# A change to a kernel

A Trainium2 kernel in raw Bass. Each change is traced through the code before it is run; then its result is given, and at the end why.

## The inputs

The reference program's inputs, by name, type and shape:

~~~text
L0_attn_x: float32 [8, 512, 256]
L0_attn_qw: float32 [256, 256]
L0_attn_qb: float32 [256]
L0_attn_kw: float32 [256, 256]
L0_attn_vw: float32 [256, 256]
L0_attn_vb: float32 [256]
L0_attn_ow: float32 [256, 256]
L0_attn_ob: float32 [256]
L0_attn_lna_w: float32 [256]
L0_attn_lnb_w: float32 [256]
L0_attn_lnc_w: float32 [16]
L0_attn_lnd_w: float32 [16]
L0_attn_lqw: float32 [16, 16]
L0_attn_lqb: float32 [16]
L0_attn_lkw: float32 [16, 16]
L0_attn_lkb: float32 [16]
L0_attn_lvw: float32 [16, 16]
L0_attn_lvb: float32 [16]
L0_ffn_router_weight: float32 [32, 256]
L0_ffn_router_bias: float32 [32]
L0_ffn_gate_w: float32 [32, 128, 256]
L0_ffn_up_w: float32 [32, 128, 256]
L0_ffn_down_w: float32 [32, 256, 128]
L0_ffn_shared_gate_w: float32 [256, 256]
L0_ffn_shared_up_w: float32 [256, 256]
L0_ffn_shared_down_w: float32 [256, 256]
~~~

## The kernel

This version passes the check below. Parts that the changes do not touch are left out, as marked.

~~~python
from contextlib import ExitStack
import numpy as np
import concourse.bass as bass
from concourse import mybir
F32 = mybir.dt.float32
BF16 = mybir.dt.bfloat16
I32 = mybir.dt.int32
U16 = mybir.dt.uint16
U32 = mybir.dt.uint32
ALU = mybir.AluOpType
ACT = mybir.ActivationFunctionType
AX = mybir.AxisListType
P = 128
BATCH, CTX, D = 8, 512, 256
HEADS, HD = 16, 16
ROWS = 16
TOKENS = BATCH * CTX
TT = TOKENS // P
REST = (CTX - ROWS) // ROWS
E, I, TOPK = 32, 128, 4
GROUPS, GSIZE, TOPG = 4, 8, 2
PAIRS = TOKENS * TOPK
KC = D // P
EPS = 1e-5
MASKED = -1e30
ITERATIONS = 3
DIFF_LIMIT, DIFF_FACTOR = 0.01, 0.1
ROUTE_SCALE = 2.5
SLOT_TILES = 160
assert (PAIRS + E * (P - 1)) // P <= SLOT_TILES
GROUPS_OF_TILES = [(1, 9), (9, 17), (17, 25), (25, 32)]
POOL_GROUPS = [2, 3]
OUT_GROUPS = [(0, 1), (1, 9), (9, 17), (17, 25), (25, 28), (28, 30), (30, 32)]
LOADS = 8
CODE = 0x800
HOTS = 8
HOTBUFS = 4
CODED = 5
N_MASKS = 20
N_CONSTS = 26
STEPS = 12
WEIGHT_PARTS = 2 * TOPK + 2
SHARED_AT = [10, 11]
EXPERTS_AT = [s for s in range(STEPS) if s not in SHARED_AT]
NEXP = len(EXPERTS_AT)
BODIES = SLOT_TILES // NEXP
FIXED = BODIES - 2
LATE = TT - FIXED
SUMS_FIRST = 8
LATE_NAMED = 5
RING = 5
LAG = 3
EIDS = 12
assert LATE % 2 == 0 and NEXP == 2 * RING
ATT_STEPS = 4 + 6 * ITERATIONS - 1 + 3
LOGIT_STEPS = [4 + 6 * it + 2 for it in range(ITERATIONS)]
TILES_AT = [0, 0, 8, 8, 8, 7] + [0] * (ATT_STEPS - 6)
ROUTED_AT = 5
assert sum(TILES_AT) == TT - 1 and TILES_AT[ROUTED_AT]
ROOTS = [1, 1, GROUPS_OF_TILES[0], GROUPS_OF_TILES[1], HEADS, GROUPS_OF_TILES[2], GROUPS_OF_TILES[3],
         *[HEADS] * ITERATIONS, 1]
ROW_PARTS = [("lna", D), ("lnb", D), ("ob", D), ("lqb", HD), ("lkb", HD), ("lvb", HD), ("lnc", HD),
             ("lnd", HD), ("bias", E)]
ROW_AT = {}
for _name, _n in ROW_PARTS:
    ROW_AT[_name] = (sum(n for _, n in ROW_PARTS[:len(ROW_AT)]), _n)
ROW_LEN = sum(n for _, n in ROW_PARTS)
def wait_count(eng, sem, body, per_body, offset, loop_from=1):
    if isinstance(body, int):
        count = body * per_body + offset
        if per_body == STEPS:
            count -= max(0, body - FIXED) * (STEPS - NEXP)
        if count > 0:
            eng.wait_ge(sem, count)
    else:
        assert loop_from * per_body + offset > 0
        eng.wait_ge(sem, body * per_body + offset)
def used_parts(eng, slots, part):
    for body in range(FIXED, BODIES):
        with eng.If(slots > body * NEXP * P):
            part(body)
def late_loop(eng, parts, first):
    def turn_of(turn):
        for i in range(2):
            for part, offset in parts:
                if not isinstance(turn, int) or 0 <= 2 * turn + i + offset < LATE:
                    part(turn, i + offset)
# ... lines 88 to 94 left out
def build_program(nc, x, qkvo, gate_up, down, sh_gate_up, sh_down, router, rows, cols, local, out,
                  tokens_dram, pairs_dram):
    ctx = ExitStack()
    with ctx:
        def sb(name, shape, dt=F32):
            return ctx.enter_context(nc.sbuf_tensor(name, shape, dt))
        def sem(name):
            return ctx.enter_context(nc.semaphore(name))
        two_banks = [ctx.enter_context(nc.psum_tensor(f"two_banks{i}", [P, 2, 512], F32)) for i in range(4)]
        bank = [two_banks[i // 2][:, i % 2, :] for i in range(8)]
# ... lines 105 to 113 left out
        ident = sb("ident", [P, P])
# ... lines 115 to 125 left out
        eids = sb("eids", [1, BODIES, EIDS], I32)
        def row(name):
            a, n = ROW_AT[name]
            return row_sb[:, a:a + n]
# ... lines 130 to 132 left out
        def piece(k, n=1):
            return scratch[:, k * TT * E:(k + n) * TT * E]
# ... lines 135 to 150 left out
        loopb = sb("loopb", [P, 22 * D])
        def lb(k, n=1):
            return loopb[:, k * D:(k + n) * D]
# ... lines 154 to 192 left out
        blockw = lb(0, 3).rearrange("p (m h d) -> p m h d", m=6, d=HD)[:, 0:3]
        at_a, at_b, at_c = lb(3), lb(4), lb(5)
        at_d = lb(6)
        inT = lb(7, 2).rearrange("p (m c t) -> p m c t", m=2, c=KC)
        q_cur = lb(9).rearrange("p (c t) -> p c t", c=KC)
        at_T = lb(10).rearrange("p (c t) -> p c t", c=KC)
        att_out = lb(11, 3).rearrange("p (i n) -> p i n", i=3)
        prob = lb(14, 2)
        probT = lb(16, 2).rearrange("p (j t) -> p j t", j=4)
        keys = att_mem[:, 8 * D:16 * D].rearrange("p (c h t) -> p c h t", c=KC, t=P)
        vals = lb(18, 4).rearrange("p (g n) -> p g n", g=4)
        hst = sb("hst", [P, 6, HEADS])
        dsum = sb("dsum", [P, 4])
        stop_i = sb("stop_i", [P, 1], I32)
        ones_f = lb(0, 3)[:, 4 * P:5 * P]
        att_x_in = sem("att_x_in")
        x_in = [sem(f"x_in{g}") for g in range(len(GROUPS_OF_TILES))]
# ... lines 210 to 213 left out
        bias_added = sem("bias_added")
        var_ready = sem("var_ready")
        rstd_ready = sem("rstd_ready")
        norm_ready = sem("norm_ready")
        xn_ready = sem("xn_ready")
        xn_turned = sem("xn_turned")
        xnT_ready = sem("xnT_ready")
        logits_done = sem("logits_done")
        tok_stored = [sem(f"tok_stored{s}") for s in range(4)]
        att_ready = sem("att_ready")
        att_pe = sem("att_pe")
        att_exp = sem("att_exp")
        dve_seq = sem("dve_seq")
        pool_seq = sem("pool_seq")
        scores_done = sem("scores_done")
        hot_ready = sem("hot_ready")
        counts_done = sem("counts_done")
        places_ready = sem("places_ready")
        places_hot = sem("places_hot")
        pairs_hot = sem("pairs_hot")
        pairs_used = sem("pairs_used")
        rows_hot = sem("rows_hot")
        pairs_coded = sem("pairs_coded")
        codes_kept = sem("codes_kept")
        ecol_ready = sem("ecol_ready")
# ... lines 239 to 263 left out
        late_hid = sem("late_hid")
        late_hturned = sem("late_hturned")
        late_hT = sem("late_hT")
        late_down = sem("late_down")
        late_y = sem("late_y")
        late_added = sem("late_added")
        pairs_in = [sem(f"pairs_in{s}") for s in range(LOADS)]
        added = sem("added")
        tile_summed = sem("tile_summed")
        stored = sem("stored")
        turn_ps = [bank[0][:, 0:D].rearrange("p (c t) -> p c t", c=KC),
                   bank[1][:, 0:D].rearrange("p (c t) -> p c t", c=KC)]
        logit_ps = [bank[2], bank[3]]
        att_ps = bank[4:8]
        x_rest = x[:, ROWS:CTX, :].rearrange("b (q j) d -> b q (j d)", j=REST)
        out_rest = out[:, ROWS:CTX, :].rearrange("b (q j) d -> b q (j d)", j=REST)
        tok_tiles = tokens_dram.rearrange("(p t) d -> p t d", t=TT)
        pair_tiles = pairs_dram.rearrange("(p t k) d -> p t (k d)", t=TT, k=TOPK)
        tile_order = list(range(1, TT)) + [0]
        block = ctx.enter_context(nc.Block())
        @block.sync
        def _(sp):
            sp.dma_start(x_sb[:, 0, :], x[:, 0:ROWS, :]).then_inc(att_x_in, 16)
            sp.dma_start(row_sb[:, :], rows.to_broadcast([P, ROW_LEN])).then_inc(small_in, 16)
            sp.dma_start(rt_w[:, :, :], router).then_inc(small_in, 16)
            for g, (a, b) in enumerate(GROUPS_OF_TILES):
# ... lines 290 to 318 left out
            def store(a, b):
                if b == 1:
                    sp.dma_start(out[:, 0:ROWS, :], x_sb[:, 0, :]).then_inc(stored, 16)
                else:
                    sp.dma_start(out_rest[:, :, (a - 1) * D:(b - 1) * D],
                                 x_sb[:, a:b, :].rearrange("p j d -> p (j d)")).then_inc(stored, 16)
# ... lines 325 to 340 left out
            def const(ins):
                made[0] += 1
                ins.then_inc(consts_made, 1)
                pool.wait_ge(consts_made, made[0])
# ... lines 345 to 349 left out
            def inverse_root(what):
                rstds[0] += 1
                pool.wait_ge(var_ready, rstds[0])
                if what == HEADS:
                    pool.tensor_tensor(hst[:, 3, :], hst[:, 2, :], half[:, 0:HEADS], ALU.pow).then_inc(rstd_ready, 1)
                else:
                    a, b = (0, 1) if what == 1 else what
                    pool.tensor_tensor(rstd[:, a:b], var_e[:, a:b], half[:, a:b], ALU.pow).then_inc(rstd_ready, 1)
# ... lines 358 to 405 left out
            def gather(k, index):
                pool.indirect_dma_start(out=xg[:, k, :], out_offset=None, in_=tokens_dram,
                                        in_offset=bass.IndirectOffsetOnAxis(ap=index, axis=0)
                                        ).then_inc(gathered[k], 16)
            for k in range(RING):
                gather(k, tok_at[:, k:k + 1])
            def wait_before_dma(sem_, body, per_body, offset):
                wait_count(pool, sem_, body, per_body, offset)
                if not isinstance(body, int):
                    pool.sem_inc(pool_seq, 1)
            def scatter_rows(u, index):
                pool.indirect_dma_start(out=pairs_dram, out_offset=bass.IndirectOffsetOnAxis(ap=index, axis=0),
                                        in_=yb[u], in_offset=None, bounds_check=PAIRS - 1,
                                        oob_is_err=False).then_inc(scattered[u], 16)
            def scatter(body, u):
                back, column = divmod(u, NEXP)
                if column % RING == 0:
                    wait_before_dma(pairs_staged, body, 2, 2 * back + column // RING + 1)
                wait_before_dma(y_ready, body, STEPS, back * STEPS + EXPERTS_AT[column] + 1)
                scatter_rows(column, stage_s[:, column:column + 1])
            def body_of(body, first, last):
                for u, step in enumerate(EXPERTS_AT):
                    k = u % RING
                    if k == 0:
                        wait_before_dma(tokens_staged, body, 2, 1 + u // RING)
                    if not (last and u >= NEXP - RING):
                        wait_before_dma(x_turned, body, STEPS, step + 1)
                        gather(k, stage_g[:, u:u + 1])
                    if not (first and u < LAG):
                        scatter(body, u - LAG)
# ... lines 436 to 458 left out
            def late_input(turn, i):
                if isinstance(turn, int) and 2 * turn + i < LATE_NAMED:
                    return
                wait_count(pool, late_turned, turn, 2, i - 1, 2)
                src = late_x[:, 2 * turn + i, :] if isinstance(turn, int) else (
                    late_x[:, bass.ds(turn * 2 + i, 1), :].rearrange("p a d -> p (a d)"))
                pool.tensor_copy(xs[:, i % 2, :], src).then_inc(late_ready, 1)
            def late_gating(turn, i):
                wait_count(pool, late_gated, turn, 2, i + 1, 2)
                wait_count(pool, late_hturned, turn, 2, i - 1, 2)
                pool.tensor_tensor(late_h[:, i % 2], late_silu[:, i % 2], late_up[:, i % 2], ALU.mult
                                   ).then_inc(late_hid, 1)
            def late_add(turn, i):
                wait_count(pool, late_y, turn, 2, i + 1, 2)
                if isinstance(turn, int):
                    xt = x_sb[:, TT - LATE + 2 * turn + i, :]
                else:
                    xt = x_sb[:, bass.ds(turn * 2 + (TT - LATE + i), 1), :].rearrange("p a d -> p (a d)")
                pool.tensor_tensor(xt, xt, late_out[i % 2], ALU.add).then_inc(late_added, 1)
# ... lines 478 to 481 left out
        def _(act):
# ... lines 483 to 485 left out
            def normalise(n, t):
                if n >= 4:
                    act.wait_ge(tok_stored[n % 4], 16 * (n // 4))
                    act.wait_ge(xn_turned, n - 3)
                act.activation(xn[:, n % 4, :], x_sb[:, t, :], ACT.Identity, bias=shift[:, t:t + 1],
                               scale=rstd[:, t:t + 1]).then_inc(xn_ready, 1)
            def keep_turned(n):
                act.wait_ge(xn_turned, n + 1)
                if n >= 2:
                    act.wait_ge(logits_done, n - 1)
                act.activation(xnT[:, n % 2], turn_ps[n % 2], ACT.Copy).then_inc(xnT_ready, 1)
            def scores(a, b):
                for h in range(2):
                    lo, hi = max(a, 16 * h), min(b, 16 * h + 16)
                    if lo < hi:
                        act.activation(sc3[:, lo:hi, :], logit_ps[h][:, (lo - 16 * h) * E:(hi - 16 * h) * E]
                                       .rearrange("p (t e) -> p t e", e=E), ACT.Sigmoid).then_inc(scores_done, 1)
            def load_table(function):
                act.activation(table_out[:, :], half[:, 0:1], function)
            act.wait_ge(consts_made, 1)
            n = exps = 0
            for step, tiles in enumerate(TILES_AT):
# ... lines 508 to 525 left out
                if step + 1 in LOGIT_STEPS:
                    act.wait_ge(att_pe, step + 1)
                    act.activation(at_T[:, :, :].rearrange("p c t -> p (c t)"), att_ps[1][:, 0:D], ACT.Copy
                                   ).then_inc(att_ready, 1)
                if step - 1 in LOGIT_STEPS:
                    act.wait_ge(att_pe, step + 1)
                    act.activation(probT[:, :, :].rearrange("p j t -> p (j t)"), att_ps[3][:, :], ACT.Copy
                                   ).then_inc(att_ready, 1)
# ... lines 534 to 542 left out
            def code_pairs(i):
                for b in range(HOTBUFS):
                    act.wait_ge(rows_hot, i * HOTBUFS + b + 1)
                    for h in range(CODED):
                        if isinstance(i, int):
                            scale = code_f[:, b * HOTS + h:b * HOTS + h + 1]
                        else:
                            scale = code_f[:, bass.ds(i * (HOTBUFS * HOTS) + (b * HOTS + h), 1)]
                        ins = act.activation(hotr[b][:, :, h], hotr[b][:, :, h], ACT.Copy, scale=scale)
                    ins.then_inc(pairs_coded, 1)
# ... lines 553 to 555 left out
            def keep_x(body, step):
                wait_count(act, x_turned, body, STEPS, step + 1)
                wait_count(act, gu_done, body, STEPS, step - 1)
                act.activation(xT[:, step % 2], turn_ps[step % 2], ACT.Copy).then_inc(xT_ready, 1)
            def gate(body, step):
                wait_count(act, gu_done, body, STEPS, step + 1)
                wait_count(act, hid_ready, body, STEPS, step - 1)
                act.activation(silu[:, step % 2], bank[2 + step % 2][:, 0:I], ACT.Silu).then_inc(silu_done, 1)
            def stage_tokens(body, h):
                for k in range(RING):
                    wait_count(act, gathered[k], body, 16 * 2, 16 * h if not isinstance(body, int) or body else 0)
                at, first = h * RING, body * NEXP + h * RING
                act.activation(stage_g[:, at:at + RING], tok_at[:, bass.ds(first + RING, RING)], ACT.Copy
                               ).then_inc(tokens_staged, 1)
            def stage_pairs(body, h):
                for k in range(RING):
                    wait_count(act, scattered[h * RING + k], body, 16, 0)
                at, first = h * RING, body * NEXP + h * RING
                act.activation(stage_s[:, at:at + RING], pair_at[:, bass.ds(first, RING)], ACT.Copy
                               ).then_inc(pairs_staged, 1)
            def part(body):
                keep_x(body, 0)
                keep_x(body, 1)
                for step in range(NEXP):
                    gate(body, step)
                    if step + 2 < NEXP:
                        keep_x(body, step + 2)
                through(body)
            def through(body):
                for written in (xT_ready, silu_done):
                    wait_count(act, written, body + 1, STEPS, 0)
            def body_of(body, last):
                for step in range(STEPS):
                    gate(body, step)
                    if not (last and step + 2 >= STEPS):
                        keep_x(body, step + 2)
                    if step in (0, RING):
                        stage_pairs(body, step // RING)
                    if step == RING - 3 and not (isinstance(body, int) and body == 0):
                        stage_tokens(body, 1)
                    if step == NEXP - 3 and not last:
                        stage_tokens(body + 1, 0)
# ... lines 598 to 610 left out
            def late_keep_x(turn, i):
                wait_count(act, late_turned, turn, 2, i + 1, 2)
                wait_count(act, late_gu, turn, 2, i - 1, 2)
                act.activation(xT[:, i % 2], turn_ps[i % 2], ACT.Copy).then_inc(late_xT, 1)
            def late_gate(turn, i):
                wait_count(act, late_gu, turn, 2, i + 1, 2)
                wait_count(act, late_hid, turn, 2, i - 1, 2)
                gu = bank[2 + i % 2][:, :].rearrange("p (m k i) -> p m k i", m=2, k=2)
                act.activation(late_silu[:, i % 2].rearrange("p (m i) -> p m i", m=2), gu[:, :, 0, :], ACT.Silu)
                act.activation(late_up[:, i % 2].rearrange("p (m i) -> p m i", m=2), gu[:, :, 1, :], ACT.Copy
                               ).then_inc(late_gated, 1)
            def late_keep_hid(turn, i):
                wait_count(act, late_hturned, turn, 2, i + 1, 2)
                wait_count(act, late_down, turn, 2, i - 1, 2)
                act.activation(late_hidT[:, i % 2].rearrange("p m t -> p (m t)"), bank[4 + i % 2][:, 0:2 * P], ACT.Copy
                               ).then_inc(late_hT, 1)
            def late_keep_y(turn, i):
                wait_count(act, late_down, turn, 2, i + 1, 2)
                wait_count(act, late_added, turn, 2, i - 1, 2)
                act.activation(late_out[i % 2], bank[6 + i % 2][:, 0:D], ACT.Copy).then_inc(late_y, 1)
            act.wait_ge(experts_done, 3)
            late_loop(act, [(late_gate, 0), (late_keep_x, 1), (late_keep_hid, -1), (late_keep_y, -2)],
                      first=lambda: late_keep_x(0, 0))
        @block.tensor
        def _(pe):
            pe.wait_ge(consts_made, 3)
            pe.wait_ge(small_in, 32)
            def turn(n):
                pe.wait_ge(xn_ready, n + 1)
                if n >= 2:
                    pe.wait_ge(xnT_ready, n - 1)
                for c in range(KC):
                    ins = pe.transpose(turn_ps[n % 2][:, c, :], xn[:, n % 4, c * P:(c + 1) * P], ident[:, :])
                ins.then_inc(xn_turned, 1)
            def logits(n, t):
                pe.wait_ge(xnT_ready, n + 1)
                o = logit_ps[t // 16][:, (t % 16) * E:(t % 16 + 1) * E]
                for c in range(KC):
                    ins = pe.matmul(o, xnT[:, n % 2, c, :], rt_w[:, c, :], start=(c == 0), stop=(c == KC - 1),
                                    skip_group_check=True)
                ins.then_inc(logits_done, 1)
            step, turned = [0], [0]
            def after_dve():
                for _ in range(TILES_AT[step[0]]):
                    n = turned[0]
                    turn(n)
                    if n:
                        logits(n - 1, tile_order[n - 1])
                    turned[0] += 1
                if step[0] == ROUTED_AT:
                    logits(TT - 2, tile_order[TT - 2])
                step[0] += 1
                pe.wait_ge(att_ready, step[0])
            after_dve()
            pe.wait_ge(attw_in, 48)
            for m, src in enumerate((at_a, at_b)):
                for c in range(KC):
                    ins = pe.transpose(att_ps[0][:, (m * KC + c) * P:(m * KC + c + 1) * P],
                                       src[:, c * P:(c + 1) * P], ident[:, :])
            ins.then_inc(att_pe, 1)
            after_dve()
            for m, src in ((0, 0), (1, 1), (2, 1)):
                for c in range(KC):
                    for k in range(KC):
                        ins = pe.matmul(att_ps[1 + m][:, c * P:(c + 1) * P], w4[:, m, k, c * P:(c + 1) * P],
                                        inT[:, src, k, :], start=(k == 0), stop=(k == KC - 1))
            ins.then_inc(att_pe, 1)
            after_dve()
            for m, src in ((0, at_T), (1, at_d.rearrange("p (c t) -> p c t", c=KC))):
                for c in range(KC):
                    ins = pe.matmul(att_ps[m][:, c * P:(c + 1) * P], src[:, c, :],
                                    blockw[:, 1 + m].rearrange("p h d -> p (h d)"), start=True, stop=True)
            ins.then_inc(att_pe, 1)
            after_dve()
            for c in range(KC):
                ins = pe.transpose(att_ps[2][:, c * P:(c + 1) * P], at_a[:, c * P:(c + 1) * P], ident[:, :])
            for g in range(4):
                ins = pe.matmul(att_ps[(0, 3)[g // 2]][:, (g % 2) * D:(g % 2 + 1) * D],
                                spread[:, g].rearrange("p a t -> p (a t)"), at_b, start=True, stop=True)
            ins.then_inc(att_pe, 1)
            for it in range(ITERATIONS):
                after_dve()
                for c in range(KC):
                    ins = pe.matmul(att_ps[0][:, c * P:(c + 1) * P], q_cur[:, c, :],
                                    blockw[:, 0].rearrange("p h d -> p (h d)"), start=True, stop=True)
                ins.then_inc(att_pe, 1)
                after_dve()
                for c in range(KC):
                    ins = pe.transpose(att_ps[1][:, c * P:(c + 1) * P], at_a[:, c * P:(c + 1) * P], ident[:, :])
                ins.then_inc(att_pe, 1)
                after_dve()
                for g in range(4):
                    for c in range(KC):
                        ins = pe.matmul(att_ps[2][32 * g:32 * g + 32, c * D:(c + 1) * D],
                                        at_T[:, c, 32 * g:32 * g + 32],
                                        keys[:, c, :, 32 * g:32 * g + 32], start=True, stop=True)
                ins.then_inc(att_pe, 1)
                after_dve()
                for j in range(4):
                    ins = pe.transpose(att_ps[3][:, j * P:(j + 1) * P], prob[:, j * P:(j + 1) * P], ident[:, :])
                ins.then_inc(att_pe, 1)
                after_dve()
                for g in range(4):
                    for j in range(4):
                        ins = pe.matmul(att_ps[0][32 * g:32 * g + 32, 64 * j:64 * j + 64],
                                        probT[:, j, 32 * g:32 * g + 32], vals[:, g, 64 * j:64 * j + 64],
                                        start=True, stop=True)
                ins.then_inc(att_pe, 1)
                if it < ITERATIONS - 1:
                    after_dve()
                    for c in range(KC):
                        ins = pe.transpose(att_ps[1][:, c * P:(c + 1) * P],
                                           att_out[:, it, c * P:(c + 1) * P], ident[:, :])
                    ins.then_inc(att_pe, 1)
            after_dve()
            pe.matmul(att_ps[2][:, 0:1], ones_f[:, :], dsum[:, 0:1], start=True, stop=True).then_inc(att_pe, 1)
            after_dve()
            for c in range(KC):
                ins = pe.transpose(att_ps[1][:, c * P:(c + 1) * P], at_a[:, c * P:(c + 1) * P], ident[:, :])
            ins.then_inc(att_pe, 1)
            after_dve()
            for k in range(KC):
                ins = pe.matmul(att_ps[0][:, 0:D], at_T[:, k, :], w4[:, 3, k, :], start=(k == 0), stop=(k == KC - 1))
            ins.then_inc(att_pe, 1)
            assert step[0] == ATT_STEPS
            def pairs_before(a, b):
                for k in range(TOPK):
                    ins = pe.matmul(bank[4 + a // 16][:, (a % 16) * E:((b - 1) % 16 + 1) * E], lower[:, :],
                                    hot_b[:, k, a:b, :].rearrange("p t e -> p (t e)"),
                                    start=(k == 0), stop=(k == TOPK - 1), skip_group_check=True)
                return ins
            def pairs_of(a, b):
                at = (a + 1) % TT
                for h in range(2):
                    o = bank[6 + h].rearrange("p (e t) -> p e t", t=TT)[:, :, at:at + b - a]
                    for k in range(TOPK):
                        ins = pe.matmul(o, ones_b[:, :], hot_b[:, k, a:b, 16 * h:16 * h + 16].rearrange("p t e -> p e t"),
                                        start=(k == 0), stop=(k == TOPK - 1), skip_group_check=True)
                return ins
            pe.wait_ge(hot_ready, 1)
# ... lines 751 to 760 left out
            def codes(i, first=False, last=False):
                for b in range(HOTBUFS):
                    pe.wait_ge(pairs_hot, i * HOTBUFS + b + 1)
                    pe.wait_ge(pairs_coded, i * HOTBUFS + b + 1)
                    for h in range(HOTS):
                        ins = pe.matmul(bank[0][:, 0:SLOT_TILES], hotr[b][:, :, h], hotj[b][:, :, h],
                                        start=(first and b == h == 0),
                                        stop=(last and b == HOTBUFS - 1 and h == HOTS - 1))
                    ins.then_inc(pairs_used, 1)
# ... lines 770 to 792 left out
            def gate_up_of(body, step, eid):
                wait_count(pe, xT_ready, body, STEPS, step + 1)
                wait_count(pe, hid_ready, body, STEPS, step - 1)
                for c in range(KC):
                    if eid is None:
                        w = sgu_w[:, SHARED_AT.index(step), c, :]
                    else:
                        w = gu_w[:, bass.ds(eid, 1), c, :].rearrange("p a i -> p (a i)")
                    ins = pe.matmul(bank[2 + step % 2][:, 0:2 * I], xT[:, step % 2, c, :], w, start=(c == 0),
                                    stop=(c == KC - 1))
                ins.then_inc(gu_done, 1)
            def turn_hid(body, step):
                wait_count(pe, hid_ready, body, STEPS, step + 1)
                wait_count(pe, hidT_ready, body, STEPS, step - 1)
                pe.transpose(bank[4 + step % 2][:, 0:P], hid[:, step % 2], ident[:, :]).then_inc(hid_turned, 1)
            def down_of(body, step, eid):
                wait_count(pe, hidT_ready, body, STEPS, step + 1)
                wait_count(pe, y_ready, body, STEPS, step - 1)
                if eid is None:
                    w = sdn_w[:, SHARED_AT.index(step % STEPS), :]
                else:
                    w = dn_w[:, bass.ds(eid, 1), :].rearrange("p a d -> p (a d)")
                pe.matmul(bank[6 + step % 2][:, 0:D], hidT[:, step % 2], w, start=True, stop=True).then_inc(y_done, 1)
            def body_of(body, first, last, steps=STEPS):
                src = (eids[0:1, body, 0:NEXP] if isinstance(body, int)
# ... lines 818 to 836 left out
            def part(body):
                turn_x(body, 0)
                turn_x(body, 1)
                body_of(body, True, True, NEXP)
# ... lines 841 to 849 left out
            def late_turn(turn, i):
                if isinstance(turn, int):
                    src = late_x[:, 2 * turn + i, :]
                else:
                    src = xs[:, i % 2, :]
                    wait_count(pe, late_ready, turn, 2, i + 1 - LATE_NAMED, 2)
                wait_count(pe, late_xT, turn, 2, i - 1, 2)
                for c in range(KC):
                    ins = pe.transpose(turn_ps[i % 2][:, c, :], src[:, c * P:(c + 1) * P], ident[:, :])
                ins.then_inc(late_turned, 1)
            def late_gate_up(turn, i):
                wait_count(pe, late_xT, turn, 2, i + 1, 2)
                wait_count(pe, late_gated, turn, 2, i - 1, 2)
                for m in range(2):
                    for c in range(KC):
                        ins = pe.matmul(bank[2 + i % 2][:, m * 2 * I:(m + 1) * 2 * I], xT[:, i % 2, c, :],
                                        sgu_w[:, m, c, :], start=(c == 0), stop=(c == KC - 1))
                ins.then_inc(late_gu, 1)
            def late_turn_hid(turn, i):
                wait_count(pe, late_hid, turn, 2, i + 1, 2)
                wait_count(pe, late_hT, turn, 2, i - 1, 2)
                for m in range(2):
                    ins = pe.transpose(bank[4 + i % 2][:, m * P:(m + 1) * P], late_h[:, i % 2, m * P:(m + 1) * P],
                                       ident[:, :])
                ins.then_inc(late_hturned, 1)
            def late_down_of(turn, i):
                wait_count(pe, late_hT, turn, 2, i + 1, 2)
                wait_count(pe, late_y, turn, 2, i - 1, 2)
                for m in range(2):
                    ins = pe.matmul(bank[6 + i % 2][:, 0:D], late_hidT[:, i % 2, m, :], sdn_w[:, m, :],
                                    start=(m == 0), stop=(m == 1))
                ins.then_inc(late_down, 1)
# ... lines 882 to 886 left out
        def _(dve):
            done = [0]
            def seq(ins):
                done[0] += 1
                ins.then_inc(dve_seq, 1)
                dve.wait_ge(dve_seq, done[0])
            roots = [0]
            def root():
                roots[0] += 1
                dve.wait_ge(rstd_ready, roots[0])
            def ask_root(a, b):
                dve.tensor_scalar(var_e[:, a:b], mv[:, a:b, 1:2].rearrange("p t a -> p (t a)"), EPS, None, ALU.add
                                  ).then_inc(var_ready, 1)
            def shifts(a, b):
                root()
                dve.scalar_tensor_tensor(shift[:, a:b], mv[:, a:b, 0:1].rearrange("p t a -> p (t a)"), -1.0,
                                         rstd[:, a:b], ALU.mult, ALU.mult).then_inc(norm_ready, 1)
            def statistics(g):
                a, b = GROUPS_OF_TILES[g]
# ... lines 906 to 918 left out
            def route(a, b):
                n = b - a
                TG = n * GROUPS
                dve.wait_ge(scores_done, 3 if a == 0 else 2)
                dve.wait_ge(consts_made, N_CONSTS)
                sel_ab = sel[:, a * E:b * E]
# ... lines 925 to 931 left out
                seq(dve.tensor_tensor(lo, s8[:, :, 0:4], s8[:, :, 4:8], ALU.min))
                yield
                for level, width in enumerate((2, 1)):
                    h_new, h_min, l_max, l_new = [work[:, 1 + level, k * TG:(k + width) * TG].rearrange(
# ... lines 936 to 941 left out
                    hi, lo = h_new, l_new
                    yield
                def groups(k):
                    return small[:, k, 0:TG].rearrange("p (t g) -> p t g", g=GROUPS)
                gs, beats = groups(0), groups(1)
                seq(dve.tensor_tensor(small[:, 0, 0:TG], hi.rearrange("p n a -> p (n a)"),
                                      lo.rearrange("p n a -> p (n a)"), ALU.add))
                dve.tensor_copy(beats, iota_g[:, :].unsqueeze(1).to_broadcast([P, n, GROUPS]))
                wins = []
                for d in range(1, GROUPS):
                    c = groups(1 + d)[:, :, 0:GROUPS - d]
                    ins = dve.tensor_tensor(c, gs[:, :, 0:GROUPS - d], gs[:, :, d:GROUPS], ALU.is_ge)
                    wins.append(c)
                seq(ins)
                yield
                for d, c in enumerate(wins, 1):
                    seq(dve.tensor_tensor(beats[:, :, 0:GROUPS - d], beats[:, :, 0:GROUPS - d], c, ALU.add))
                    seq(dve.tensor_tensor(beats[:, :, d:GROUPS], beats[:, :, d:GROUPS], c, ALU.subtract))
                yield
                seq(dve.tensor_scalar(small[:, 5, 0:TG], small[:, 1, 0:TG], float(GROUPS - TOPG), None, ALU.is_ge))
                seq(dve.tensor_tensor(s8, s8, small[:, 5, 0:TG].unsqueeze(2).to_broadcast([P, TG, GSIZE]), ALU.mult))
                yield
                for t in range(a, b):
                    ins = dve.max(top8[:, t, :], sel3[:, t - a, :])
                    if t % 8 == 7:
                        yield
                seq(ins)
                for t in range(a, b):
                    ins = dve.max_index(idx8[:, t, :], top8[:, t, :], sel3[:, t - a, :])
                    if t % 8 == 7:
                        yield
                seq(ins)
                seq(dve.tensor_copy(idxf[:, a:b, :], idx8[:, a:b, 0:TOPK]))
                for k in range(TOPK):
                    ins = dve.tensor_tensor(hot_b[:, k, a:b], iota_e[:, :].unsqueeze(1).to_broadcast([P, n, E]),
                                            idxf[:, a:b, k:k + 1].to_broadcast([P, n, E]), ALU.is_equal)
                    if k == TOPK - 1:
                        ins.then_inc(hot_ready, 1)
                    yield
            others = route(1, TT)
            def fill(parts):
                for _ in range(parts):
                    next(others, None)
            pes, exps = [0], [0]
            def to_pe(ins):
                ins.then_inc(att_ready, 1)
            def from_pe():
                pes[0] += 1
                dve.wait_ge(att_pe, pes[0])
            def by_scalar():
                pes[0] += 1
            dve.wait_ge(att_x_in, 16)
            x0 = x_sb[:, 0, :]
            def centred(dst, src):
                seq(dve.bn_stats(stats[:, 0, :], src))
                seq(dve.bn_aggr(mv[:, 0, :], stats[:, 0, :]))
                ask_root(0, 1)
                root()
                seq(dve.tensor_scalar(dst, src, mv[:, 0, 0:1], rstd[:, 0:1], ALU.subtract, ALU.mult))
            centred(at_c, x0)
            centred(at_d, at_c)
            dve.wait_ge(small_in, 32)
# ... lines 1004 to 1033 left out
            def heads(ap):
                return ap.rearrange("p (h d) -> p h d", d=HD)
            def per_head(ap):
                return ap.unsqueeze(2).to_broadcast([P, HEADS, HD])
            def per_dim(ap):
                return ap.unsqueeze(1).to_broadcast([P, HEADS, HD])
            def head_norm(dst, ps, bias, weight, fill_wait):
                seq(dve.tensor_tensor(heads(at_c), heads(ps), per_dim(row(bias)), ALU.add))
                seq(dve.tensor_tensor(at_d, at_c, at_c, ALU.mult))
                seq(dve.tensor_reduce(hst[:, 0, :], heads(at_d), AX.X, ALU.add))
                dve.tensor_scalar(hst[:, 2, :], hst[:, 0, :], 1.0 / HD, EPS, ALU.mult, ALU.add).then_inc(var_ready, 1)
                fill_wait()
                root()
                seq(dve.tensor_tensor(heads(at_c), heads(at_c), per_head(hst[:, 3, :]), ALU.mult))
                return dve.tensor_tensor(heads(dst), heads(at_c), per_dim(row(weight)), ALU.mult)
            seq(dve.tensor_tensor(heads(at_b), heads(att_ps[1][:, 0:D]), per_dim(row("lvb")), ALU.add))
            to_pe(head_norm(at_a, att_ps[0][:, 0:D], "lkb", "lnd", lambda: statistics(2)))
            shifts(*GROUPS_OF_TILES[2])
            statistics(3)
            shifts(*GROUPS_OF_TILES[3])
            from_pe()
            for c in range(KC):
                dve.tensor_tensor(keys[:, c], att_ps[2][:, c * P:(c + 1) * P].unsqueeze(1).to_broadcast([P, HEADS // 2, P]),
                                  head_mask[:, :].unsqueeze(2).to_broadcast([P, HEADS // 2, P]), ALU.mult)
            for g in range(4):
                ps = att_ps[(0, 3)[g // 2]][:, (g % 2) * D:(g % 2 + 1) * D]
                ins = dve.tensor_tensor(vals[:, g].rearrange("p (j q d) -> p j q d", j=4, q=4),
                                        ps.rearrange("p (j q d) -> p j q d", j=4, q=4),
                                        quad_mask[:, :].unsqueeze(1).unsqueeze(3).to_broadcast([P, 4, 4, HD]), ALU.mult)
            to_pe(ins)
            prob3 = prob.rearrange("p (h k) -> p h k", k=32)
            def per_row(ap):
                return ap.unsqueeze(2).to_broadcast([P, HEADS, 32])
            for it in range(ITERATIONS):
                from_pe()
                to_pe(head_norm(at_a, att_ps[0][:, 0:D], "lqb", "lnc", lambda: fill(2 if it else 0)))
                by_scalar()
                fill(2)
                from_pe()
                seq(dve.tensor_tensor(prob3, att_ps[2][:, :].rearrange("p (h k) -> p h k", k=32),
                                      batch_mask[:, :, :].rearrange("p a k -> p (a k)").unsqueeze(1).to_broadcast([P, HEADS, 32]),
                                      ALU.add))
                seq(dve.tensor_reduce(hst[:, 0, :], prob3, AX.X, ALU.max))
                exps[0] += 2
                dve.tensor_tensor(prob3, prob3, per_row(hst[:, 0, :]), ALU.subtract).then_inc(att_exp, 1)
                dve.wait_ge(att_exp, exps[0])
                to_pe(dve.tensor_reduce(hst[:, 1, :], prob3, AX.X, ALU.add))
                by_scalar()
                fill(2)
                from_pe()
                seq(dve.reciprocal(hst[:, 4, :], hst[:, 1, :]))
                o = att_out[:, it, :]
                ins = dve.tensor_tensor(heads(o), heads(att_ps[0][:, 0:D]), per_head(hst[:, 4, :]), ALU.mult)
                if it < ITERATIONS - 1:
                    to_pe(ins)
                    fill(1)
                    from_pe()
                    to_pe(dve.tensor_tensor(q_cur[:, :, :].rearrange("p c t -> p (c t)"),
                                            q_cur[:, :, :].rearrange("p c t -> p (c t)"), att_ps[1][:, 0:D], ALU.add))
                    fill(1)
                else:
                    seq(ins)
            for _ in others:
                pass
            seq(dve.tensor_tensor(at_b, att_out[:, 1, :], att_out[:, 0, :], ALU.subtract))
            to_pe(dve.tensor_reduce(dsum[:, 0:1], at_b, AX.X, ALU.add, apply_absolute_value=True))
            from_pe()
            seq(dve.tensor_scalar(dsum[:, 1:2], att_ps[2][:, 0:1], 1.0 / (TOKENS * D), None, ALU.mult))
            seq(dve.tensor_scalar(dsum[:, 2:3], dsum[:, 1:2], DIFF_FACTOR, DIFF_LIMIT, ALU.mult, ALU.add))
            seq(dve.tensor_tensor(dsum[:, 3:4], dsum[:, 1:2], dsum[:, 2:3], ALU.is_lt))
            seq(dve.tensor_copy(stop_i[:, :], dsum[:, 3:4]))
            seq(dve.tensor_copy(at_a, att_out[:, 2, :]))
            to_pe(dve.copy_predicated(at_a, stop_i[:, 0:1].to_broadcast([P, D]), att_out[:, 1, :]))
            from_pe()
            to_pe(dve.tensor_copy(at_T[:, :, :].rearrange("p c t -> p (c t)"), att_ps[1][:, 0:D]))
            from_pe()
            seq(dve.tensor_tensor(at_a, x0, row("ob"), ALU.add))
            seq(dve.tensor_tensor(x0, att_ps[0][:, 0:D], at_a, ALU.add))
            seq(dve.bn_stats(stats[:, 0, :], x0))
            seq(dve.bn_aggr(mv[:, 0, :], stats[:, 0, :]))
            ask_root(0, 1)
            shifts(0, 1)
            rest, number, tiles, ends = (e_row[:, k, :] for k in range(4))
            counts = two_banks[3][:, :, :].rearrange("p h (e t) -> p (h e) t", t=TT)
            dve.memset(e_row[:, :, :], 0.0)
            resets_et = resets.rearrange("p (e t) -> p e t", t=TT)
            seq(dve.memset(resets, 1.0))
            dve.memset(resets_et[:, :, 0:1], 0.0)
            dve.wait_ge(counts_done, 1)
            seq(dve.tensor_reduce(rest, counts[:, :, 2:TT], AX.X, ALU.add))
            seq(dve.tensor_tensor(rest, rest, counts[:, :, 0:1].rearrange("p e a -> p (e a)"), ALU.add))
            for _ in route(0, 1):
# ... lines 1126 to 1131 left out
            seq(dve.scalar_tensor_tensor(number, counts[:, :, 1:2].rearrange("p e a -> p (e a)"), float(P - 1), rest,
                                         ALU.add, ALU.add))
            seq(dve.tensor_scalar(number, number, 2 * PAIRS - P, None, ALU.bitwise_and))
            seq(dve.tensor_copy(tiles, number))
            seq(dve.tensor_tensor_scan(ends, e_row[:, 6, :], tiles, 0.0, ALU.add, ALU.add))
            seq(dve.tensor_tensor(counts[:, :, 0:1].rearrange("p e a -> p (e a)"), ends, tiles, ALU.subtract))
            seq(dve.tensor_tensor_scan(before, resets, two_banks[3][:, :, :].rearrange("p h n -> p (h n)"), 0.0,
                                       ALU.mult, ALU.add))
            pos3 = pos.rearrange("p (t e) -> p t e", e=E)
            dve.wait_ge(counts_done, 3)
# ... lines 1142 to 1157 left out
            def hot_pairs(i, first=False):
                for b in range(HOTBUFS):
                    if not first:
                        dve.wait_ge(pairs_used, i * HOTBUFS + b - (HOTBUFS - 1))
                    def by(columns, h, n):
                        at = b * HOTS + h
                        columns = (columns[:, at:(b + 1) * HOTS] if first
                                   else columns[:, bass.ds(i * (HOTBUFS * HOTS) + at, HOTS - h)])
                        return columns.unsqueeze(1).to_broadcast([P, n, HOTS - h])
# ... lines 1167 to 1170 left out
                    dve.tensor_tensor(hotr[b][:, :, CODED:HOTS], hotr[b][:, :, CODED:HOTS], by(codes_b, CODED, P),
                                      ALU.mult).then_inc(pairs_hot, 1)
            hot_pairs(0, first=True)
            with dve.Fori(1, TT * TOPK // (HOTBUFS * HOTS)) as i:
# ... lines 1175 to 1190 left out
            dve.tensor_copy(eids[0:1, :, 0:NEXP], bank[1][0:1, 0:SLOT_TILES].rearrange("p (b n) -> p b n", n=NEXP)
                            ).then_inc(tables_ready, 1)
            dve.tensor_scalar(tok_at[:, :], pair_0, 2, None, ALU.arith_shift_right).then_inc(tables_ready, 1)
            sum4 = small[:, 6, 0:TT]
            hot_score = cnt.rearrange("p (t e) -> p t e", e=E)
# ... lines 1196 to 1210 left out
            def hidden(body, step):
                wait_count(dve, silu_done, body, STEPS, step + 1)
                wait_count(dve, hid_turned, body, STEPS, step - 1)
                dve.tensor_tensor(hid[:, step % 2], silu[:, step % 2], bank[2 + step % 2][:, I:2 * I], ALU.mult
                                  ).then_inc(hid_ready, 1)
            def keep_hid(body, step):
                wait_count(dve, hid_turned, body, STEPS, step + 1)
                wait_count(dve, y_done, body, STEPS, step - 1)
                dve.tensor_copy(hidT[:, step % 2], bank[4 + step % 2][:, 0:P]).then_inc(hidT_ready, 1)
            def keep_y(body, step):
                s = step % STEPS
# ... lines 1222 to 1235 left out
            def drain(body, steps):
                keep_hid(body, steps - 1)
                keep_y(body, steps - 2)
                keep_y(body, steps - 1)
                for written in (hid_ready, hidT_ready, y_ready):
                    wait_count(dve, written, body + 1, STEPS, 0)
            def part(body):
                for step in range(NEXP):
                    hidden(body, step)
                    if step >= 1:
                        keep_hid(body, step - 1)
                    if step >= 2:
                        keep_y(body, step - 2)
                drain(body, NEXP)
            def body_of(body, first):
                for step in range(STEPS):
                    hidden(body, step)
                    if not (first and step < 1):
                        keep_hid(body, step - 1)
                    if not (first and step < 2):
                        keep_y(body, step - 2)
                    if first and 1 <= step <= WEIGHT_PARTS:
                        weights(step - 1)
# ... lines 1259 to 1266 left out
            for t in range(0, TT - SUMS_FIRST, 2):
                for k in range(TOPK):
                    for tile in (t, t + 1):
# ... lines 1270 to 1275 left out
                        ins = dve.scalar_tensor_tensor(x_sb[:, tile, :], load4[:, tile % LOADS, k, :],
                                                       wts[:, tile, k:k + 1], x_sb[:, tile, :], ALU.mult, ALU.add)
                        ins.then_inc(added if k < TOPK - 1 else tile_summed, 1)
            sums = (TT - SUMS_FIRST) * (TOPK - 1)
            def add_sums(t):
                for tile in (t, t + 1):
                    dve.wait_ge(added, sums_at[tile])
                    dve.wait_ge(late_added, tile - (TT - LATE) + 1)
                    dve.tensor_tensor(x_sb[:, tile, :], x_sb[:, tile, :], load4[:, tile % LOADS, 0, :], ALU.add
                                      ).then_inc(tile_summed, 1)
# ... lines 1286 to 1303 left out
def kernel(**inputs):
# ... lines 1305 to 1307 left out
    def chunked(w):
        w = w.reshape(*w.shape[:-2], -1, P, w.shape[-1])
        return np.ascontiguousarray(np.moveaxis(w, -2, 0))
# ... lines 1311 to 1314 left out
    arrays = {
# ... lines 1316 to 1324 left out
        "in_local": np.ascontiguousarray(
            np.stack([np.tile(a[n].T, (P // HD, 1)) for n in ("lqw", "lkw", "lvw")], axis=1)),
    }
    nc = bacc.Bacc("TRN2", target_bir_lowering=False, num_devices=1)
    args = [nc.dram_tensor(n, v.shape, mybir.dt.from_np(v.dtype), kind="ExternalInput").ap()
            for n, v in arrays.items()]
    out = nc.dram_tensor("out", (BATCH, CTX, D), F32, kind="ExternalOutput").ap()
    tokens_dram = nc.dram_tensor("tokens_dram", (TOKENS, D), F32).ap()
    pairs_dram = nc.dram_tensor("pairs_dram", (PAIRS, D), F32).ap()
# ... lines 1334 to 1337 left out
~~~

## The check

Each version is built for the chip and then run in the instruction-level simulator with its race detector on. The run must end, and the outputs must be finite and agree with the reference within bounds. A version can fail by a data race, a semaphore race, a deadlock, NaN or inf, wrong values, a read of memory that it has not written, or a refusal by the build. The simulator fills memory that was never written with NaN and refuses most reads of bytes that still belong to an earlier tile.

## Change 1, to the kernel above

~~~diff
--- before.py
+++ after.py
@@ -52,7 +52,7 @@
 LAG = 3
 EIDS = 12
 assert LATE % 2 == 0 and NEXP == 2 * RING
-ATT_STEPS = 4 + 6 * ITERATIONS - 1 + 3
+ATT_STEPS = 4 + 6 * ITERATIONS - 1 + 2
 LOGIT_STEPS = [4 + 6 * it + 2 for it in range(ITERATIONS)]
 TILES_AT = [0, 0, 8, 8, 8, 7] + [0] * (ATT_STEPS - 6)
 ROUTED_AT = 5
@@ -223,6 +223,8 @@
         att_ready = sem("att_ready")
         att_pe = sem("att_pe")
         att_exp = sem("att_exp")
+        diff_ready = sem("diff_ready")
+        diff_summed = sem("diff_summed")
         dve_seq = sem("dve_seq")
         pool_seq = sem("pool_seq")
         scores_done = sem("scores_done")
@@ -273,6 +275,7 @@
         stored = sem("stored")
         turn_ps = [bank[0][:, 0:D].rearrange("p (c t) -> p c t", c=KC),
                    bank[1][:, 0:D].rearrange("p (c t) -> p c t", c=KC)]
+        diff_ps = bank[1][:, D:D + 1]
         logit_ps = [bank[2], bank[3]]
         att_ps = bank[4:8]
         x_rest = x[:, ROWS:CTX, :].rearrange("b (q j) d -> b q (j d)", j=REST)
@@ -694,6 +697,9 @@
                     ins = pe.matmul(att_ps[0][:, c * P:(c + 1) * P], q_cur[:, c, :],
                                     blockw[:, 0].rearrange("p h d -> p (h d)"), start=True, stop=True)
                 ins.then_inc(att_pe, 1)
+                if it == ITERATIONS - 1:
+                    pe.wait_ge(diff_ready, 1)
+                    pe.matmul(diff_ps, ones_f[:, :], dsum[:, 0:1], start=True, stop=True).then_inc(diff_summed, 1)
                 after_dve()
                 for c in range(KC):
                     ins = pe.transpose(att_ps[1][:, c * P:(c + 1) * P], at_a[:, c * P:(c + 1) * P], ident[:, :])
@@ -723,10 +729,9 @@
                                            att_out[:, it, c * P:(c + 1) * P], ident[:, :])
                     ins.then_inc(att_pe, 1)
             after_dve()
-            pe.matmul(att_ps[2][:, 0:1], ones_f[:, :], dsum[:, 0:1], start=True, stop=True).then_inc(att_pe, 1)
-            after_dve()
             for c in range(KC):
-                ins = pe.transpose(att_ps[1][:, c * P:(c + 1) * P], at_a[:, c * P:(c + 1) * P], ident[:, :])
+                ins = pe.transpose(att_ps[1][:, c * P:(c + 1) * P], att_out[:, ITERATIONS - 1, c * P:(c + 1) * P],
+                                   ident[:, :])
             ins.then_inc(att_pe, 1)
             after_dve()
             for k in range(KC):
@@ -1064,9 +1069,24 @@
             prob3 = prob.rearrange("p (h k) -> p h k", k=32)
             def per_row(ap):
                 return ap.unsqueeze(2).to_broadcast([P, HEADS, 32])
+            def difference():
+                seq(dve.tensor_tensor(at_b, att_out[:, 1, :], att_out[:, 0, :], ALU.subtract))
+                dve.tensor_reduce(dsum[:, 0:1], at_b, AX.X, ALU.add, apply_absolute_value=True
+                                  ).then_inc(diff_ready, 1)
+            def decide():
+                dve.wait_ge(diff_summed, 1)
+                seq(dve.tensor_scalar(dsum[:, 1:2], diff_ps, 1.0 / (TOKENS * D), None, ALU.mult))
+                seq(dve.tensor_scalar(dsum[:, 2:3], dsum[:, 1:2], DIFF_FACTOR, DIFF_LIMIT, ALU.mult, ALU.add))
+                seq(dve.tensor_tensor(dsum[:, 3:4], dsum[:, 1:2], dsum[:, 2:3], ALU.is_lt))
+                seq(dve.tensor_copy(stop_i[:, :], dsum[:, 3:4]))
+            def while_root(it):
+                if it == ITERATIONS - 1:
+                    decide()
+                elif it:
+                    fill(2)
             for it in range(ITERATIONS):
                 from_pe()
-                to_pe(head_norm(at_a, att_ps[0][:, 0:D], "lqb", "lnc", lambda: fill(2 if it else 0)))
+                to_pe(head_norm(at_a, att_ps[0][:, 0:D], "lqb", "lnc", lambda: while_root(it)))
                 by_scalar()
                 fill(2)
                 from_pe()
@@ -1086,28 +1106,23 @@
                 ins = dve.tensor_tensor(heads(o), heads(att_ps[0][:, 0:D]), per_head(hst[:, 4, :]), ALU.mult)
                 if it < ITERATIONS - 1:
                     to_pe(ins)
-                    fill(1)
+                    if it == 1:
+                        difference()
+                    else:
+                        fill(1)
                     from_pe()
                     to_pe(dve.tensor_tensor(q_cur[:, :, :].rearrange("p c t -> p (c t)"),
                                             q_cur[:, :, :].rearrange("p c t -> p (c t)"), att_ps[1][:, 0:D], ALU.add))
                     fill(1)
                 else:
                     seq(ins)
+            to_pe(dve.copy_predicated(att_out[:, 2, :], stop_i[:, 0:1].to_broadcast([P, D]), att_out[:, 1, :]))
             for _ in others:
                 pass
-            seq(dve.tensor_tensor(at_b, att_out[:, 1, :], att_out[:, 0, :], ALU.subtract))
-            to_pe(dve.tensor_reduce(dsum[:, 0:1], at_b, AX.X, ALU.add, apply_absolute_value=True))
-            from_pe()
-            seq(dve.tensor_scalar(dsum[:, 1:2], att_ps[2][:, 0:1], 1.0 / (TOKENS * D), None, ALU.mult))
-            seq(dve.tensor_scalar(dsum[:, 2:3], dsum[:, 1:2], DIFF_FACTOR, DIFF_LIMIT, ALU.mult, ALU.add))
-            seq(dve.tensor_tensor(dsum[:, 3:4], dsum[:, 1:2], dsum[:, 2:3], ALU.is_lt))
-            seq(dve.tensor_copy(stop_i[:, :], dsum[:, 3:4]))
-            seq(dve.tensor_copy(at_a, att_out[:, 2, :]))
-            to_pe(dve.copy_predicated(at_a, stop_i[:, 0:1].to_broadcast([P, D]), att_out[:, 1, :]))
             from_pe()
             to_pe(dve.tensor_copy(at_T[:, :, :].rearrange("p c t -> p (c t)"), att_ps[1][:, 0:D]))
+            seq(dve.tensor_tensor(at_a, x0, row("ob"), ALU.add))
             from_pe()
-            seq(dve.tensor_tensor(at_a, x0, row("ob"), ALU.add))
             seq(dve.tensor_tensor(x0, att_ps[0][:, 0:D], at_a, ALU.add))
             seq(dve.bn_stats(stats[:, 0, :], x0))
             seq(dve.bn_aggr(mv[:, 0, :], stats[:, 0, :]))
~~~

### Trace

1. The diff, in order.
 - `ATT_STEPS` goes from 4+18-1+3 = 24 to 23. `TILES_AT` shortens with it.
 - New semaphores `diff_ready` and `diff_summed`.
 - New name `diff_ps = bank[1][:, D:D + 1]`: PSUM bank 1, column 256.
 - PE: in iteration 2, after the q matmul, a wait on `diff_ready` and the ones matmul into `diff_ps`.
 - PE: the old ones matmul into `att_ps[2]` goes with its `after_dve()`. The final transposes read `att_out[:, 2]` instead of `at_a`.
 - DVE: new `difference()` (writes `at_b`, `dsum[:, 0:1]`), `decide()` (writes `dsum[:, 1:4]`, `stop_i`) and `while_root`.
 - DVE: iteration 1 calls `difference()` in place of `fill(1)`. `copy_predicated` now works in place on `att_out[:, 2]`. The `at_a` sum moves ahead of the last `from_pe()`.

2. Step count. PE calls `after_dve()` 4 times before the loop, 6 + 6 + 5 = 17 times inside, and 2 times after: 23. The assert `step[0] == ATT_STEPS` holds. `TILES_AT` has 6 + 17 = 23 entries and sums to 31 = TT - 1. The ACT loop over it has its last printed logit action at step 19 (`step - 1` = 18), so dropping index 23 removes none of those; lines 508 to 525 are left out.

3. `att_pe` against `pes`. PE increments 4 times before the loop. Iteration 0 gives 5 to 10, iteration 1 gives 11 to 16, iteration 2 gives 17 to 21. The transposes give 22 and the w4 matmuls 23. DVE enters the loop at 4. Its waits and `by_scalar()` calls are 5, (6), 7, (8), 9, 10; then 11 to 16; then 17, (18), 19, (20), 21; and after the loop 22 and 23. The numbers match.

4. `att_ready`. DVE and ACT together supply 21 increments by the end of the loop's PE steps. The in-place `copy_predicated` supplies 22, which releases the transposes. The `at_T` copy supplies 23, which releases the w4 matmuls. The removed reduce took its increment away with the removed `after_dve()`, so no wait is left short.

5. Can the new handshake deadlock? DVE raises `diff_ready` in iteration 1 before its `from_pe()` for 16. PE waits on it in iteration 2 after raising `att_pe` to 17. DVE passes 17, asks for the root, then waits for `diff_summed` in `decide()`. PE needs nothing further from DVE for that matmul. Pool serves `var_ready` independently, and the number of `root()` calls is unchanged. No cycle appears.

6. Bank 1. Does the matmul collide with tile turning? Tiles are turned by PE step 5, and `logits` waits for `xnT_ready`, up to 31, so the ACT reads of `turn_ps` are over. The remaining tile 0 would be normalised only after DVE's later `shifts(0, 1)`, well after the `decide()` read. The matmul has `start=True`, which clears bits over its bank only, and no accumulation group is open in bank 1: the turns there are transposes. DVE reads `diff_ps` after `diff_summed`, an increment attached to the matmul itself. The operand is one PSUM input, legal on VectorE.

7. `ones_f` is read earlier than before. Its writer is left out. `route(1, TT)` starts at `fill(2)` in iteration 0 with `dve.wait_ge(consts_made, N_CONSTS)`, and later `att_ready` increments carry that order to PE before iteration 2. If it is one of those constants, it is ordered.

8. `at_b` in `difference()`. PE last read it in the `spread` matmuls, `att_pe` 4, which DVE waited for before building `keys`. `head_norm` uses `at_c` and `at_d`, so nothing in the loop holds live data in `at_b`. The write is free.

9. Inputs of `difference()`. The preceding lines in iteration 1 are
 `o = att_out[:, it, :]`
 `ins = dve.tensor_tensor(heads(o), heads(att_ps[0][:, 0:D]), per_head(hst[:, 4, :]), ALU.mult)`
 `to_pe(ins)`.
 `to_pe` only does `ins.then_inc(att_ready, 1)`; it has no wait. With it = 1 the branch goes directly to
 `seq(dve.tensor_tensor(at_b, att_out[:, 1, :], att_out[:, 0, :], ALU.subtract))`.
 Is there any wait between the write of `att_out[:, 1, :]` and this read? `seq` puts its wait after the subtraction, not before it. The last wait before the write is the one of `seq(dve.reciprocal(...))`, which covers earlier instructions only. The next `from_pe()`, for 16, follows `difference()`. So nothing orders the two.

10. Does queue order on the Vector engine suffice? The Trainium skill's page "VectorE: DVE Perf Modes" says it does not: the pipeline drain leaves a same-engine read-after-write unsafe, with a measured case of the next op reading the tail of a just-written tile stale. No Vector instruction stands between the writer and the reader here. `att_out[:, 0, :]` is safe, because it was written an iteration earlier and many waits have passed. The pair on `att_out[:, 1, :]`, 256 fp32 columns on 128 partitions, is unordered on every schedule.

11. In the old text the subtraction came after the loop, past iteration 2's `from_pe()` and `seq` waits, all later than the iteration 1 write. The move to iteration 1 is what removes that cover.

12. Remaining places. `decide()` chains all its writes with `seq`, so `stop_i` is settled before `copy_predicated`. `att_out[:, 2]` was closed by `seq(ins)`, and PE reads it after `att_ready` 22. The `at_a` write before `from_pe()` meets no PE reader, since iteration 2's transposes of `at_a` ended at `att_pe` 18. `at_T` is overwritten only after 22, later than the logits matmuls at 19. The postponed `fill` parts are drained by `for _ in others` before later use. These hold.

13. Weighing. Counts, handshake and bank use close. One fault stands: DVE reads `att_out[:, 1, :]` directly after writing it, with only a PE-facing increment and no wait. It does not depend on data or timing, and a race detector should meet it in iteration 1, before any value could be compared. The forecast is a data race in SBUF.

Verdict before the run: it fails with a data race (chance of passing: 6 in 100).

### Result

The version failed with a data race.

~~~text
RaceCondition: Single-core race (core 0)
READ(loopb) without proper synchronization with prior op WRITE(loopb) which is DVE instruction #202, but this READ is only synchronized with DVE instructions through #201.
Prior Instruction I-4823 : DVE TensorTensor wait:S[dve_seq]>=58 out=[dt.float32@loopb_set+3072:[[5632, 128], [1, 256]]] in=[dt.float32@two_banks2_set:[[1024, 128], [1, 256]], dt.float32@hst_set+64:[[96, 128], [1, 16], [0, 16]]] op=AluOpType.mult  update:S[att_ready]++1
Current Instruction I-4824 : DVE TensorTensor out=[dt.float32@loopb_set+1024:[[5632, 128], [1, 256]]] in=[dt.float32@loopb_set+3072:[[5632, 128], [1, 256]], dt.float32@loopb_set+2816:[[5632, 128], [1, 256]]] op=AluOpType.subtract  update:S[dve_seq]++1
~~~

## Trying a fix

Step 9 found this: I-4823 is its write of `att_out[:, 1, :]` (DVE #202, `loopb` offset 3072), I-4824 its subtraction, covered only through #201. The repair needs a wait covering `att_ready` 16; the existing `from_pe()` for 16 supplies it once `difference()` follows.

~~~diff
--- before.py
+++ after.py
@@ -1107,12 +1107,12 @@
                 if it < ITERATIONS - 1:
                     to_pe(ins)
+                    fill(1)
+                    from_pe()
+                    to_pe(dve.tensor_tensor(q_cur[:, :, :].rearrange("p c t -> p (c t)"),
+                                            q_cur[:, :, :].rearrange("p c t -> p (c t)"), att_ps[1][:, 0:D], ALU.add))
                     if it == 1:
                         difference()
                     else:
                         fill(1)
-                    from_pe()
-                    to_pe(dve.tensor_tensor(q_cur[:, :, :].rearrange("p c t -> p (c t)"),
-                                            q_cur[:, :, :].rearrange("p c t -> p (c t)"), att_ps[1][:, 0:D], ALU.add))
-                    fill(1)
                 else:
                     seq(ins)
~~~

PE transposes only after the write's increment to `att_ready` 16, and DVE then waits for `att_pe` 16, so the subtraction is ordered. `diff_ready` still rises before DVE waits for 17, so the handshake cannot close a cycle, and every count stays. What remains is a second fault hidden by the early stop, most likely around `ones_f`, whose writer is left out, or bank 1. Both look ordered, so passing is likely. Chance of passing: 88 in 100.

The patched version failed with a data race.

~~~text
RaceCondition: Single-core race (core 0)
READ(loopb) without proper synchronization with prior op WRITE(loopb) which is DVE instruction #240, but this READ is only synchronized with DVE instructions through #239.
Prior Instruction I-4875 : DVE TensorTensor wait:S[att_pe]>=19 out=[dt.float32@loopb_set+3584:[[5632, 128], [1, 512]]] in=[dt.float32@two_banks3_set:[[1024, 128], [1, 512]], dt.float32@batch_mask_set:[[32, 128], [0, 16], [1, 32]]] op=AluOpType.add  update:S[dve_seq]++1
Current Instruction I-4877 : DVE TensorReduce wait:S[dve_seq]>=68 out=[dt.float32@hst_set:[[96, 128], [1, 16]]] in=[dt.float32@loopb_set+3584:[[5632, 128], [32, 16], [1, 32]]] op=AluOpType.max axis=AxisListType.X  update:S[dve_seq]++1
~~~

### A second try, on top of the first

The first fault is gone; another that it hid shows. #202 plus eight fill instructions, twelve through `at_a`'s final product and sixteen more put #239 at the end of `fill(2)` in iteration 2. That is a `t == 31` instruction of `route`: `if t % 8 == 7:` yields before `seq(ins)`. The prob addition #240 then takes count 68. On resumption `seq(ins)` adds its increment to the earlier #239, so #239 itself brings `dve_seq` to 68 and the wait of I-4877 no longer covers #240. Change 1's replaced `fill` calls set it off: an odd number of parts is dropped before this boundary, which formerly did not fall there. The repair must count and await the last instruction before yielding, in both the `max` and `max_index` loops, wherever fills fall.

~~~diff
--- before.py
+++ after.py
@@ -969,12 +969,14 @@
                 for t in range(a, b):
                     ins = dve.max(top8[:, t, :], sel3[:, t - a, :])
+                    if t == b - 1:
+                        seq(ins)
                     if t % 8 == 7:
                         yield
-                seq(ins)
                 for t in range(a, b):
                     ins = dve.max_index(idx8[:, t, :], top8[:, t, :], sel3[:, t - a, :])
+                    if t == b - 1:
+                        seq(ins)
                     if t % 8 == 7:
                         yield
-                seq(ins)
                 seq(dve.tensor_copy(idxf[:, a:b, :], idx8[:, a:b, 0:TOPK]))
                 for k in range(TOPK):
~~~

Each loop still makes one increment and one wait, now before control leaves `route`, so `dve_seq` counts follow program order whatever the fill positions. `route(0, 1)` reaches `t == b - 1` at 0 and keeps its wait. The number of parts is unchanged. The remaining risk is a third fault later on, perhaps in a left-out `yield` of `route` or a read of `ones_f`; the message shows that iteration 2 has already passed `decide()`. Chance of passing: 88 in 100.

The patched version passed the check.

The patched version passed; it was not run on a chip. It confirms that both races are gone in the simulator and cures them, keeping the early decision. `difference()` no longer overlaps the PE transposes. Only the two `route` edits together are tested, on top of the first try. The second cause's "twelve through `at_a`'s final product" is thirteen: 202 + 8 + 13 + 16 = 239. Which of the two loops ends at #239 rests on left-out yields. No other printed place needs mending.

## Why change 1 failed

Two rules decide. The message and the Trainium skill's VectorE page give the first: DRAIN does not make a same-engine read-after-write safe. Before the change, iteration 1's `from_pe()` and later waits protected this read. The second follows from a wait for at least a count: an increment that the program text attaches late, to an instruction emitted earlier, can stand in for the one that the wait meant. The old `fill` boundaries missed that yield. A chip is exposed to both hazards, since each read directly follows its write on the Vector engine with no wait that covers it; this kernel was not run on one.

The trace in hindsight. The forecast was right about the first fault. Steps 9 and 10 decided it, and the message confirms that exact pair.

Step 12 passed over the changed `fill` counts: it asked only whether the postponed parts were drained, not whether a `fill` could now stop at a yield in front of `seq(ins)`. The second run showed that one does, in iteration 2. So step 13 was wrong that the counts close and that one fault stands: the `dve_seq` count had this second fault, which the first stop hid.

Step 7 rested on the left-out writer of `ones_f`, and said so. Step 2 noted left-out ACT lines. The patched version keeps the counts, the `diff_ready` and `diff_summed` handshake and the bank 1 matmul, so its pass supports steps 2 to 7 for the simulator, not for a chip.

To carry over. When a block is moved to stand directly behind the Vector instruction that writes its input, check for a Vector-side wait between them; an increment meant for another engine does not order the read unless the Vector engine waits before it, on that count or on one that the other engine raises after it, and a wait after the read is too late. When the move also changes where interleaved work pauses, check that no pause between an instruction and the attaching of its counted increment lets other code count and wait on the same semaphore.
